# A change to a kernel

A Trainium2 kernel in Tile. Each change is traced through the code before it is run; then its result is given, and at the end why.

## The inputs

From the reference program:

~~~python
kernel_name = 'mk_recurrent_d1_jaxref_r4_7b965c'
~~~

The reference program's inputs, by name, type and shape:

~~~text
L0_attn_x: float32 [4, 1024, 256]
L0_attn_time_mix_k: float32 [256]
L0_attn_time_mix_v: float32 [256]
L0_attn_time_mix_r: float32 [256]
L0_attn_time_decay: float32 [256]
L0_attn_time_first: float32 [256]
L0_attn_Wk: float32 [256, 256]
L0_attn_Wv: float32 [256, 256]
L0_attn_Wr: float32 [256, 256]
L0_attn_Wo: float32 [256, 256]
L0_attn_ln_w: float32 [256]
L0_attn_ln_b: float32 [256]
L0_ffn_router_weight: float32 [8, 256]
L0_ffn_correction_bias: float32 [8]
L0_ffn_w_gate: float32 [8, 256, 128]
L0_ffn_w_up: float32 [8, 256, 128]
L0_ffn_w_down: float32 [8, 128, 256]
L0_ffn_sw_gate: float32 [256, 128]
L0_ffn_sw_up: float32 [256, 128]
L0_ffn_sw_down: float32 [128, 256]
~~~

## The kernel

This version passes the check below. Parts that the changes do not touch are left out, as marked.

~~~python
from contextlib import ExitStack
import concourse.bass as bass
import concourse.tile as tile
from concourse import mybir
from concourse.bass import ds, ts
from concourse.masks import make_identity
from concourse._compat import with_exitstack
F32 = mybir.dt.float32
I32 = mybir.dt.int32
AF = mybir.ActivationFunctionType
ALU = mybir.AluOpType
AX = mybir.AxisListType
ENG = mybir.EngineType
EPS = 1e-05
MK, MV, MR, DECAY, FIRST, LNW, LNB = range(7)
LOW = -1e30
ORDER = [
    ("norm", 0, 1, 1), ("norm", 1, 1, 4), ("rates",), ("squares", 0), ("turn_xn", 0, 0), ("turn_xn", 0, 1),
    ("shared_in", 0, 0), ("shared_in", 0, 1), ("shared_turn", 0), ("norm", 2, 2, 8), ("load_x", 4), ("load_x", 5),
    ("load_x", 6), ("load_x", 7), ("blank",), ("squares", 1), ("turn_xn", 1, 0), ("turn_xn", 1, 1),
    ("shared_in", 1, 0), ("shared_in", 1, 1), ("shared_turn", 1), ("norm2", 0, 2), ("choose", 0), ("place", 0),
# ... lines 22 to 84 stand in the diff
    ctx: ExitStack,
    tc: tile.TileContext,
    x: bass.AP,
    vecs: bass.AP,
    WkT: bass.AP,
    WvT: bass.AP,
    WrT: bass.AP,
    WoT: bass.AP,
    routerT: bass.AP,
# ... lines 94 to 101 left out
):
    nc = tc.nc
    P = 128
    B, T, C = x.shape
    E, _, I = w_gate.shape
    CC = C // P
    G = 512
    NT = G // P
    GPB = T // G
    NG = B * GPB
    NGRP = 2
    EPG = E // NGRP
    K = 2
    BT = T // P
    PAIRS = [(g * EPG + a, g * EPG + a + d) for d in range(1, EPG) for g in range(NGRP) for a in range(EPG - d)]
    PAIRS += [(a, EPG) for a in range(EPG)] + [(0, a) for a in range(EPG + 1, E)]
    NP = len(PAIRS)
# ... lines 119 to 127 stand in the diff
    keep = ctx.enter_context(tc.tile_pool(name="keep", bufs=1))
    tok = ctx.enter_context(tc.tile_pool(name="tok", bufs=2))
    chan = ctx.enter_context(tc.tile_pool(name="chan", bufs=2))
    ffn = ctx.enter_context(tc.tile_pool(name="ffn", bufs=2))
    exp = ctx.enter_context(tc.tile_pool(name="exp", bufs=3))
    small = ctx.enter_context(tc.tile_pool(name="small", bufs=1))
    ps_tr = ctx.enter_context(tc.tile_pool(name="ps_tr", bufs=2, space=bass.MemoryType.PSUM))
    ps_mm = ctx.enter_context(tc.tile_pool(name="ps_mm", bufs=4, space=bass.MemoryType.PSUM))
    ps_dn = ctx.enter_context(tc.tile_pool(name="ps_dn", bufs=2, space=bass.MemoryType.PSUM))
# ... lines 137 to 142 stand in the diff
    chains = {}
    def follow(inst, loose=False):
        last, since = chains.get(inst.ins.engine, (None, []))
        for other in [last] if loose or not since else since:
            if other is not None:
                tc.add_manual_dep(
                    inst.ins, other.ins.name,
                    mybir.DependencyInfo(mybir.DependencyClass.NoSync, mybir.DependencyReason.DATA),
                    reason="order of the queue",
                )
        chains[inst.ins.engine] = (last, since + [inst]) if loose else (inst, [])
        return inst
    state = {g: {} for g in range(NG)}
    def load_x(g, parts=1):
        b, h = divmod(g, GPB)
        xg = keep.tile([P, NT, CW], F32, tag=f"xn{g}", name=f"xn_{g}")
        for i in range(parts):
            n = slice(i * NT // parts, (i + 1) * NT // parts)
            rows = slice(h * G + n.start * P, h * G + n.stop * P)
            follow(nc.sync.dma_start(xg[:, n, :C], x[b, rows, :].rearrange("(n p) c -> p n c", p=P)))
        state[g]["xn"] = xg
    load_x(0, NT)
    for g in range(1, 4):
        load_x(g)
    vec = const.tile([P, CC, 7], F32, tag="vec", name="vec")
    nc.scalar.dma_start(vec, vecs)
    cbias = const.tile([P, E], F32, tag="cbias", name="cbias")
    nc.scalar.dma_start(cbias, correction_bias.partition_broadcast(P))
    ident = const.tile([P, P], F32, tag="ident", name="ident")
    make_identity(nc, ident)
    eps_t = const.tile([P, 1], F32, tag="eps", name="eps")
    nc.gpsimd.memset(eps_t, EPS)
    warm = const.tile([P, 1], F32, tag="warm", name="warm")
    nc.scalar.activation(warm, eps_t, AF.Sqrt)
    ones = const.tile([P, P], F32, tag="ones", name="ones")
    nc.gpsimd.memset(ones, 1.0)
    notyet = const.tile([P, P], F32, tag="notyet", name="notyet")
    nc.gpsimd.memset(notyet, -1.0)
    nc.gpsimd.affine_select(
        out=notyet, in_=notyet, pattern=[[-1, P]], compare_op=ALU.is_ge, fill=0.0, base=0, channel_multiplier=1
    )
    rev = const.tile([P, E], F32, tag="rev", name="rev")
    for e in range(E):
        nc.gpsimd.memset(rev[:, e : e + 1], float(E - e))
    pbase = const.tile([P, NP], F32, tag="pbase", name="pbase")
# ... lines 188 to 200 stand in the diff
    trow_i = const.tile([P, 1], I32, tag="trow_i", name="trow_i")
# ... lines 202 to 211 stand in the diff
        t = wts.tile([P, CC, C], F32, tag=name, name=name)
        nc.gpsimd.dma_start(t, w.rearrange("(c p) d -> p c d", p=P))
        return t
    wgu_s = wts.tile([P, CC, 2 * I + E + 1], F32, tag="wgus", name="wgus")
    nc.gpsimd.memset(wgu_s[:, :, 2 * I + E :], 1.0)
    wd_s = wts.tile([P, C], F32, tag="wds", name="wds")
    nc.gpsimd.dma_start(wgu_s[:, :, 0:I], sw_gate.rearrange("(c p) i -> p c i", p=P))
    nc.gpsimd.dma_start(wgu_s[:, :, I : 2 * I], sw_up.rearrange("(c p) i -> p c i", p=P))
    nc.scalar.dma_start(wgu_s[:, :, 2 * I : 2 * I + E], routerT.rearrange("(c p) e -> p c e", p=P))
# ... lines 221 to 223 left out
    wgu = wts.tile([P, E, CC, 2 * I], F32, tag="wgu", name="wgu")
    wd = wts.tile([P, E, C], F32, tag="wd", name="wd")
    for e in range(E):
        follow(nc.sync.dma_start(wgu[:, e, :, 0:I], w_gate[e].rearrange("(c p) i -> p c i", p=P)))
        follow(nc.sync.dma_start(wgu[:, e, :, I : 2 * I], w_up[e].rearrange("(c p) i -> p c i", p=P)))
        follow(nc.sync.dma_start(wd[:, e, :], w_down[e]))
    z = nc.sync.dma_start(xs[NP * REG :, :], zeros)
    apart(z, "xs")
    follow(z, loose=True)
    decay = const.tile([P, CC], F32, tag="decay", name="decay")
    first = const.tile([P, CC], F32, tag="first", name="first")
    def rates():
        nc.scalar.activation(first, vec[:, :, FIRST], AF.Exp)
        nc.scalar.activation(decay, vec[:, :, DECAY], AF.Sigmoid)
    tt = nc.vector.tensor_tensor
    squares_of = {}
    def norm(g, many, step):
        mv = small.tile([P, 4 * NT, nc.vector.BN_AGGR_DIM], F32, tag="mv", name=f"mv_{g}", bufs=2)
        rstd = small.tile([P, 4 * NT], F32, tag="rstd1", name=f"rstd1_{g}", bufs=2)
        xn = [state[g + n // NT]["xn"][:, n % NT, :C] for n in range(many * NT)]
        def scale(lo):
            part = slice(lo, lo + step)
            nc.vector.reciprocal(rstd[:, part], rstd[:, part])
            for n in range(lo, lo + step):
                nc.vector.tensor_scalar(
                    xn[n], xn[n], mv[:, n, 0:1], rstd[:, n : n + 1], ALU.subtract, ALU.mult
                )
        for lo in range(0, many * NT, step):
            for n in range(lo, lo + step):
                st = small.tile([P, nc.vector.BN_STATS_DIM], F32, tag="st", name=f"st_{g}_{n}", bufs=16)
# ... lines 254 to 259 left out
    def squares(g):
# ... lines 261 to 268 left out
    def norm2(g, many):
        b, hb = divmod(g, GPB)
        part = slice(hb * NT, (hb + many) * NT)
        def st(tag, bufs=1):
            return small.tile([P, BT], F32, tag=tag, name=f"{tag}_{g}", bufs=bufs)[:, : many * NT]
# ... lines 274 to 282 left out
    def transposed(src, c, name):
        tr = ps_tr.tile([P, G], F32, tag="tr", name=name)
# ... lines 285 to 287 left out
    def turn_xn(g, c):
# ... lines 289 to 291 left out
    def norm2_out(g):
# ... lines 293 to 299 left out
    def turn_xt(g, c):
# ... lines 301 to 306 left out
        tr = transposed(state[g]["xt"], c, f"trt_{g}_{c}")
# ... lines 308 to 311 left out
    def diff(g):
# ... lines 313 to 316 left out
    carry = {}
    route_of, scores_of, raw_of = {}, {}, {}
    def choose(b):
        sc = scores_of[b] = small.tile([P, BT, E], F32, tag="sc", name=f"sc_{b}", bufs=2)
        nc.scalar.activation(sc, raw_of[b][:, :, :E], AF.Sigmoid)
        def st(shape, tag, dtype=F32):
            return small.tile([P, *shape], dtype, tag=tag, name=f"{tag}_{b}")
# ... lines 324 to 330 left out
        hi, lo = st([BT * NGRP, 2], "hi"), st([BT * NGRP, 2], "lo")
# ... lines 332 to 364 left out
        pair = keep.tile([P, NP, BT], F32, tag=f"pair{b}", name=f"pair_{b}")
        in_grp = sel.rearrange("p (g k) n -> p g k n", g=NGRP)
        lo = 0
# ... lines 368 to 382 left out
        if b:
            tt(upto, upto, carry[b - 1][:, :, BT - 1 : BT].to_broadcast([P, NP, BT]), ALU.add)
        carry[b] = upto
        route_of[b] = {"hot": hot, "rank": rank, "pair": pair, "upto": upto}
    def place(b):
        sc = scores_of[b]
        hot, rank, pair, upto = (route_of[b][key] for key in ("hot", "rank", "pair", "upto"))
        def st(shape, tag, dtype=F32):
            return small.tile([P, *shape], dtype, tag=tag, name=f"{tag}_{b}")
        pos = ps_tr.tile([P, G], F32, tag="tr", name=f"pos_{b}")
        pos_en = pos[:, : NP * BT]
        nc.tensor.matmul(pos_en, notyet, pair.rearrange("p e n -> p (e n)"), start=True, stop=False)
        nc.tensor.matmul(pos_en, ones, upto.rearrange("p e n -> p (e n)"), start=False, stop=True)
        row = st([NP, BT], "row")
        tt(row, pos_en.rearrange("p (e n) -> p e n", e=NP), pbase.unsqueeze(2).to_broadcast([P, NP, BT]), ALU.add)
        tt(row, row, pair, ALU.mult)
        at = keep.tile([P, BT], F32, tag=f"at{b}", name=f"at_{b}")
        nc.vector.tensor_reduce(at, row.rearrange("p e n -> p n e"), AX.X, ALU.add)
        idx = keep.tile([P, BT], I32, tag=f"idx{b}", name=f"idx_{b}")
        nc.vector.tensor_copy(idx, at)
        route_of[b]["at"] = at
        both = st([K, BT, E], "both")
        tt(both, hot, sc.unsqueeze(1).to_broadcast([P, K, BT, E]), ALU.mult)
        w = st([K, BT], "w")
        nc.vector.tensor_reduce(w, both, AX.X, ALU.add)
        den = st([BT], "den")
        tt(den, w[:, 0], w[:, 1], ALU.add)
        nc.vector.tensor_scalar(den, den, 1e-20, None, ALU.add)
        nc.vector.reciprocal(den, den)
        tt(w, w, den.unsqueeze(1).to_broadcast([P, K, BT]), ALU.mult)
        by, swap = st([BT], "by"), st([BT], "swap")
        tt(swap, rank[:, 1], rank[:, 0], ALU.is_gt)
        tt(by, w[:, 1], w[:, 0], ALU.subtract)
        tt(by, by, swap, ALU.mult)
        for i in range(GPB):
            xn, n = state[b * GPB + i]["xn"], ts(i, NT)
            tt(xn[:, :, C], w[:, 0, n], by[:, n], ALU.add)
            tt(xn[:, :, C + 1], w[:, 1, n], by[:, n], ALU.subtract)
        for n in range(BT):
            xn = state[b * GPB + n // NT]["xn"]
            put = nc.gpsimd.indirect_dma_start(
                out=xs[:, :], out_offset=bass.IndirectOffsetOnAxis(ap=idx[:, n : n + 1], axis=0),
# ... lines 425 to 519 stand in the diff
        tr = ps_tr.tile([P, CC, 2, P], F32, tag="tr", name=f"tre_{u}")
        for c in range(CC):
            for j in range(2):
                nc.tensor.transpose(tr[:, c, j, :], p["xe"][:, j, ts(c, P)], ident)
        p["xeT"] = exp.tile([P, CC, 2, P], F32, tag="xeT", name=f"xeT_{u}", bufs=2)
        nc.scalar.copy(p["xeT"], tr)
    def tile_in(u, j):
        p = pairs[u]
        gu = ps_mm.tile([P, K, 2 * I], F32, tag="mm", name=f"gu_{u}_{j}")
# ... lines 529 to 533 left out
        if j == 0:
            p["act"] = exp.tile([P, 2, K, I], F32, tag="act", name=f"act_{u}", bufs=2)
        act = p["act"][:, j]
        nc.scalar.activation(act, gu[:, :, 0:I], AF.Silu)
        for k in range(K):
            nc.vector.scalar_tensor_tensor(
                act[:, k, :], act[:, k, :], p["xe"][:, j, C + k : C + k + 1], gu[:, k, I:], ALU.mult, ALU.mult
            )
    def tile_back(u):
        p = pairs[u]
        tr = ps_tr.tile([P, 2, K, P], F32, tag="tr", name=f"trh_{u}")
        for j in range(2):
            for k in range(K):
                nc.tensor.transpose(tr[:, j, k, :], p["act"][:, j, k, :], ident)
        p["hT"] = exp.tile([P, 2, K, P], F32, tag="hT", name=f"hT_{u}", bufs=2)
        nc.scalar.copy(p["hT"], tr)
    def tile_out(u):
        p = pairs[u]
        y = ps_dn.tile([P, 2, C], F32, tag="dn", name=f"ye_{u}")
        for j in range(2):
            for k, e in enumerate(tile_experts(2 * u + j)):
                nc.tensor.matmul(y[:, j, :], p["hT"][:, j, k, :], wd[:, e, :], start=(k == 0), stop=(k == K - 1))
        ye = exp.tile([P, 2, C], F32, tag="ye", name=f"yes_{u}", bufs=2)
# ... lines 557 to 562 stand in the diff
        z = nc.sync.dma_start(
            ys[NSTAT * P :, :].rearrange("(j p) c -> p j c", p=P),
            zeros[:, :C].unsqueeze(1).to_broadcast([P, NTILE - NSTAT, C]),
# ... lines 566 to 578 stand in the diff
                tile_in(u, 0)
                tile_in(u, 1)
                tile_back(u)
                tile_out(u)
    def mix(g, which):
        xtT, d = state[g]["xtT"], state[g]["d"]
        m = chan.tile([P, CC, G], F32, tag=f"mix{which}", name=f"mix{which}_{g}", bufs=1)
        for c in range(CC):
            nc.vector.scalar_tensor_tensor(
                m[:, c, :], d[:, c, :], vec[:, c, which : which + 1], xtT[:, c, 0:G], ALU.mult, ALU.add
            )
        state[g][which] = m
    def project(w, src, dc, name):
        ps = ps_mm.tile([P, G], F32, tag="mm", name=name)
        for c in range(CC):
            nc.tensor.matmul(ps, w[:, c, ts(dc, P)], src[:, c, :], start=(c == 0), stop=(c == CC - 1))
        return ps
    def gate(g):
        r = ffn.tile([P, CC, G], F32, tag="r", name=f"rs_{g}", bufs=1)
        ps = [project(wr, state[g][MR], dc, f"r_{g}_{dc}") for dc in range(CC)]
        for dc in range(CC):
            nc.scalar.activation(r[:, dc, :], ps[dc], AF.Tanh, scale=0.5)
        st = state[g]
        st["r"] = r
        if g % GPB < GPB - 1:
            st["last"] = small.tile([P, CC], F32, tag="last", name=f"last_{g}", bufs=2)
    def recur(g, dc):
        st = state[g]
        if dc == 0:
            st["A"] = chan.tile([P, CC, G], F32, tag="A", name=f"A_{g}", bufs=2)
        k_ps = project(wk, st[MK], dc, f"k_{g}_{dc}")
        S = chan.tile([P, G], F32, tag="S", name=f"S_{g}_{dc}", bufs=2)
        A = st["A"][:, dc, :]
        initial = 0.0 if g % GPB == 0 else state[g - 1]["last"][:, dc : dc + 1]
        nc.vector.tensor_tensor_scan(
            S, decay[:, dc : dc + 1].to_broadcast([P, G]), k_ps, initial, ALU.mult, ALU.add
        )
        if g % GPB < GPB - 1:
            nc.vector.tensor_copy(st["last"][:, dc : dc + 1], S[:, G - 1 : G])
        nc.vector.scalar_tensor_tensor(A, S, first[:, dc : dc + 1], k_ps, ALU.mult, ALU.add)
    def value(g, dc):
        A = state[g]["A"][:, dc, :]
        v_ps = project(wv, state[g][MV], dc, f"v_{g}_{dc}")
        rv = state[g]["r"][:, dc, :]
        nc.vector.scalar_tensor_tensor(rv, rv, 1.0, v_ps, ALU.add, ALU.mult)
        follow(nc.gpsimd.tensor_tensor(A, A, rv, ALU.mult))
    def project_out(g, h):
        A, xn = state[g]["A"], state[g]["xn"]
        ps = ps_dn.tile([P, 2, C], F32, tag="dn", name=f"y_{g}_{h}")
        for j in range(2):
            for c in range(CC):
                nc.tensor.matmul(
                    ps[:, j, :], A[:, c, ts(2 * h + j, P)], wo[:, c, :], start=(c == 0), stop=(c == CC - 1)
                )
        half = xn[:, 2 * h : 2 * h + 2, :C]
        nc.vector.scalar_tensor_tensor(half, ps, 0.5, half, ALU.mult, ALU.add)
    def shared_in(g, half):
        b, hb = divmod(g, GPB)
        st = state[g]
        if half == 0:
            st["hs"] = ffn.tile([P, NT, I], F32, tag="hs", name=f"hs_{g}", bufs=1)
            if hb == 0:
                raw_of[b] = small.tile([P, BT, E + 1], F32, tag="raw", name=f"raw_{b}", bufs=2)
        for n in range(2 * half, 2 * half + 2):
            ps = ps_mm.tile([P, 2 * I + E + 1], F32, tag="mm", name=f"sh_{g}_{n}")
            for c in range(CC):
                nc.tensor.matmul(ps, st["xnT"][:, c, ts(n, P)], wgu_s[:, c, :], start=(c == 0), stop=(c == CC - 1))
# ... lines 646 to 648 left out
            tt(h, h, ps[:, I : 2 * I], ALU.mult)
    def shared_turn(g):
        tr = ps_tr.tile([P, G], F32, tag="tr", name=f"trs_{g}")
        for n in range(NT):
            nc.tensor.transpose(tr[:, ts(n, P)], state[g]["hs"][:, n, :], ident)
        state[g]["hsT"] = keep.tile([P, G], F32, tag=f"hsT{g}", name=f"hsT_{g}")
        nc.scalar.copy(state[g]["hsT"], tr)
    xf = {}
    def final_load(g, half):
        b, hb = divmod(g, GPB)
        rows = slice(hb * G + half * (G // 2), hb * G + (half + 1) * (G // 2))
        xg = tok.tile([P, 2, C], F32, tag="xf", name=f"xf_{g}_{half}", bufs=2)
        follow(nc.sync.dma_start(xg, x[b, rows, :].rearrange("(n p) c -> p n c", p=P)))
        xf[g, half] = xg
    got_of = {}
    def fetch(g, half):
        b, hb = divmod(g, GPB)
# ... lines 666 to 675 stand in the diff
        for j in range(2):
            nc.tensor.matmul(ps[:, j, :], hs[:, ts(2 * half + j, P)], wd_s, start=True, stop=True)
        tt(o, ps, o, ALU.add)
    def final(g, half):
        o, s = got_of[g, half], state[g]["xn"][:, 2 * half : 2 * half + 2, :C]
        nc.scalar.activation(o, o, AF.Silu)
        tt(o, o, s, ALU.mult)
    def store(g, half):
        b, hb = divmod(g, GPB)
        rows = slice(hb * G + half * (G // 2), hb * G + (half + 1) * (G // 2))
        o = got_of.pop((g, half))
        follow(nc.gpsimd.tensor_tensor(o, o, xf.pop((g, half)), ALU.add))
        follow(nc.sync.dma_start(out[b, rows, :].rearrange("(n p) c -> p n c", p=P), o))
# ... lines 689 to 695 stand in the diff
    }
    UNITS["rest"] = rest
    ctx.enter_context(tc.manual_schedule(engines={ENG.PE, ENG.DVE, ENG.Activation}))
    for name, *args in ORDER:
        UNITS[name](*args)
_VECS = ["time_mix_k", "time_mix_v", "time_mix_r", "time_decay", "time_first", "ln_w", "ln_b"]
def kernel(**inputs):
    import numpy as _np
# ... lines 704 to 709 left out
    ins = {
        "x": a["L0_attn_x"],
        "vecs": vecs,
        "WkT": a["L0_attn_Wk"].T,
        "WvT": a["L0_attn_Wv"].T,
        "WrT": a["L0_attn_Wr"].T,
        "WoT": a["L0_attn_Wo"].T,
        "routerT": a["L0_ffn_router_weight"].T,
# ... lines 718 to 727 left out
    for name, v in ins.items():
        v = _np.ascontiguousarray(v)
        arrays[f"in_{name}"] = v
        args.append(nc.dram_tensor(f"in_{name}", v.shape, _mybir.dt.from_np(v.dtype), kind="ExternalInput").ap())
    shape = a["L0_attn_x"].shape
    args.append(nc.dram_tensor("out_0", shape, _mybir.dt.float32, kind="ExternalOutput").ap())
# ... lines 734 to 737 left out
~~~

## The check

Each version is built for the chip and then run in the instruction-level simulator with its race detector on. The run must end, and the outputs must be finite and agree with the reference within bounds. A version can fail by a data race, a semaphore race, a deadlock, NaN or inf, wrong values, a read of memory that it has not written, or a refusal by the build. The simulator fills memory that was never written with NaN and refuses most reads of bytes that still belong to an earlier tile. Tile gives a tile its slot at its first write; tiles of one tag take their slots in the order in which the code first writes them, while other ready work may be reordered; a deadlock over slots is found when the kernel is built.

## Change 1, to the kernel above

~~~diff
--- before.py
+++ after.py
@@ -22,63 +22,66 @@
     ("squares", 2), ("turn_xn", 2, 0), ("turn_xn", 2, 1), ("shared_in", 2, 0), ("shared_in", 2, 1),
     ("shared_turn", 2), ("norm", 4, 4, 16), ("squares", 3), ("turn_xn", 3, 0), ("turn_xn", 3, 1),
     ("shared_in", 3, 0), ("shared_in", 3, 1), ("shared_turn", 3), ("choose", 1), ("place", 1), ("norm2", 2, 2),
-    ("squares", 4), ("turn_xn", 4, 0), ("turn_xn", 4, 1), ("shared_in", 4, 0), ("shared_in", 4, 1),
+    ("plan", 0), ("squares", 4), ("turn_xn", 4, 0), ("turn_xn", 4, 1), ("shared_in", 4, 0), ("shared_in", 4, 1),
     ("shared_turn", 4), ("squares", 5), ("turn_xn", 5, 0), ("turn_xn", 5, 1), ("shared_in", 5, 0),
-    ("shared_in", 5, 1), ("shared_turn", 5), ("choose", 2), ("place", 2), ("norm2", 4, 2), ("squares", 6),
-    ("turn_xn", 6, 0), ("turn_xn", 6, 1), ("shared_in", 6, 0), ("shared_in", 6, 1), ("shared_turn", 6),
-    ("squares", 7), ("turn_xn", 7, 0), ("turn_xn", 7, 1), ("shared_in", 7, 0), ("shared_in", 7, 1),
-    ("shared_turn", 7), ("choose", 3), ("place", 3), ("norm2", 6, 2), ("norm2_out", 0), ("turn_xt", 0, 0),
-    ("turn_xt", 0, 1), ("diff", 0), ("mix", 0, 2), ("gate", 0), ("mix", 0, 0), ("recur", 0, 0), ("mix", 0, 1),
-    ("value", 0, 0), ("recur", 0, 1), ("value", 0, 1), ("project_out", 0, 0), ("project_out", 0, 1),
-    ("norm2_out", 1), ("turn_xt", 1, 0), ("turn_xt", 1, 1), ("diff", 1), ("mix", 1, 2), ("gate", 1), ("mix", 1, 0),
-    ("recur", 1, 0), ("mix", 1, 1), ("value", 1, 0), ("recur", 1, 1), ("value", 1, 1), ("project_out", 1, 0),
-    ("project_out", 1, 1), ("plan",), ("norm2_out", 2), ("turn_xt", 2, 0), ("turn_xt", 2, 1), ("diff", 2),
-    ("mix", 2, 2), ("gate", 2), ("mix", 2, 0), ("recur", 2, 0), ("mix", 2, 1), ("value", 2, 0), ("recur", 2, 1),
-    ("value", 2, 1), ("project_out", 2, 0), ("project_out", 2, 1), ("tile_load", 0), ("norm2_out", 3),
-    ("turn_xt", 3, 0), ("turn_xt", 3, 1), ("diff", 3), ("tile_load", 1), ("tile_load", 2), ("tile_turn", 0),
-    ("mix", 3, 2), ("gate", 3), ("tile_load", 3), ("tile_turn", 1), ("tile_in", 0, 0), ("tile_in", 0, 1),
-    ("mix", 3, 0), ("recur", 3, 0), ("tile_load", 4), ("tile_turn", 2), ("tile_in", 1, 0), ("tile_in", 1, 1),
-    ("tile_back", 0), ("tile_load", 5), ("tile_turn", 3), ("tile_in", 2, 0), ("tile_in", 2, 1), ("tile_back", 1),
-    ("tile_out", 0), ("mix", 3, 1), ("value", 3, 0), ("tile_load", 6), ("tile_turn", 4), ("tile_in", 3, 0),
-    ("tile_in", 3, 1), ("tile_back", 2), ("tile_out", 1), ("tile_load", 7), ("tile_turn", 5), ("tile_in", 4, 0),
-    ("tile_in", 4, 1), ("tile_back", 3), ("tile_out", 2), ("recur", 3, 1), ("tile_load", 8), ("tile_turn", 6),
-    ("tile_in", 5, 0), ("tile_in", 5, 1), ("tile_back", 4), ("tile_out", 3), ("value", 3, 1), ("tile_load", 9),
-    ("tile_turn", 7), ("tile_in", 6, 0), ("tile_in", 6, 1), ("tile_back", 5), ("tile_out", 4), ("tile_load", 10),
-    ("tile_turn", 8), ("tile_in", 7, 0), ("tile_in", 7, 1), ("tile_back", 6), ("tile_out", 5),
-    ("project_out", 3, 0), ("project_out", 3, 1), ("tile_load", 11), ("tile_turn", 9), ("tile_in", 8, 0),
-    ("tile_in", 8, 1), ("tile_back", 7), ("tile_out", 6), ("tile_load", 12), ("tile_turn", 10), ("tile_in", 9, 0),
-    ("tile_in", 9, 1), ("tile_back", 8), ("tile_out", 7), ("norm2_out", 4), ("turn_xt", 4, 0), ("turn_xt", 4, 1),
-    ("diff", 4), ("tile_load", 13), ("tile_turn", 11), ("tile_in", 10, 0), ("tile_in", 10, 1), ("tile_back", 9),
-    ("tile_out", 8), ("tile_load", 14), ("tile_turn", 12), ("tile_in", 11, 0), ("tile_in", 11, 1),
-    ("tile_back", 10), ("tile_out", 9), ("mix", 4, 2), ("gate", 4), ("tile_load", 15), ("tile_turn", 13),
-    ("tile_in", 12, 0), ("tile_in", 12, 1), ("tile_back", 11), ("tile_out", 10), ("mix", 4, 0), ("recur", 4, 0),
-    ("tile_load", 16), ("tile_turn", 14), ("tile_in", 13, 0), ("tile_in", 13, 1), ("tile_back", 12),
-    ("tile_out", 11), ("tile_turn", 15), ("tile_in", 14, 0), ("tile_in", 14, 1), ("tile_back", 13),
-    ("tile_out", 12), ("mix", 4, 1), ("value", 4, 0), ("tile_turn", 16), ("tile_in", 15, 0), ("tile_in", 15, 1),
-    ("tile_back", 14), ("tile_out", 13), ("tile_in", 16, 0), ("tile_in", 16, 1), ("tile_back", 15),
-    ("tile_out", 14), ("recur", 4, 1), ("tile_back", 16), ("tile_out", 15), ("value", 4, 1), ("tile_out", 16),
-    ("project_out", 4, 0), ("project_out", 4, 1), ("rest",), ("norm2_out", 5), ("turn_xt", 5, 0), ("turn_xt", 5, 1),
-    ("diff", 5), ("final_load", 0, 0), ("fetch", 0, 0), ("shared_out", 0, 0), ("final", 0, 0), ("store", 0, 0),
-    ("mix", 5, 2), ("gate", 5), ("mix", 5, 0), ("recur", 5, 0), ("final_load", 0, 1), ("fetch", 0, 1),
-    ("shared_out", 0, 1), ("final", 0, 1), ("store", 0, 1), ("mix", 5, 1), ("value", 5, 0), ("final_load", 1, 0),
-    ("fetch", 1, 0), ("shared_out", 1, 0), ("final", 1, 0), ("store", 1, 0), ("recur", 5, 1), ("value", 5, 1),
-    ("final_load", 1, 1), ("fetch", 1, 1), ("shared_out", 1, 1), ("final", 1, 1), ("store", 1, 1),
-    ("project_out", 5, 0), ("project_out", 5, 1), ("norm2_out", 6), ("turn_xt", 6, 0), ("turn_xt", 6, 1),
-    ("diff", 6), ("final_load", 2, 0), ("fetch", 2, 0), ("shared_out", 2, 0), ("final", 2, 0), ("store", 2, 0),
-    ("mix", 6, 2), ("gate", 6), ("mix", 6, 0), ("recur", 6, 0), ("final_load", 2, 1), ("fetch", 2, 1),
-    ("shared_out", 2, 1), ("final", 2, 1), ("store", 2, 1), ("mix", 6, 1), ("value", 6, 0), ("final_load", 3, 0),
-    ("fetch", 3, 0), ("shared_out", 3, 0), ("final", 3, 0), ("store", 3, 0), ("recur", 6, 1), ("value", 6, 1),
-    ("final_load", 3, 1), ("fetch", 3, 1), ("shared_out", 3, 1), ("final", 3, 1), ("store", 3, 1),
-    ("project_out", 6, 0), ("project_out", 6, 1), ("norm2_out", 7), ("turn_xt", 7, 0), ("turn_xt", 7, 1),
-    ("diff", 7), ("final_load", 4, 0), ("fetch", 4, 0), ("shared_out", 4, 0), ("final", 4, 0), ("store", 4, 0),
-    ("mix", 7, 2), ("gate", 7), ("mix", 7, 0), ("recur", 7, 0), ("final_load", 4, 1), ("fetch", 4, 1),
-    ("shared_out", 4, 1), ("final", 4, 1), ("store", 4, 1), ("mix", 7, 1), ("value", 7, 0), ("final_load", 5, 0),
-    ("fetch", 5, 0), ("shared_out", 5, 0), ("final", 5, 0), ("store", 5, 0), ("recur", 7, 1), ("value", 7, 1),
-    ("final_load", 5, 1), ("fetch", 5, 1), ("shared_out", 5, 1), ("final", 5, 1), ("store", 5, 1),
-    ("project_out", 7, 0), ("project_out", 7, 1), ("final_load", 6, 0), ("fetch", 6, 0), ("shared_out", 6, 0),
-    ("final", 6, 0), ("store", 6, 0), ("final_load", 6, 1), ("fetch", 6, 1), ("shared_out", 6, 1), ("final", 6, 1),
-    ("store", 6, 1), ("final_load", 7, 0), ("fetch", 7, 0), ("shared_out", 7, 0), ("final", 7, 0), ("store", 7, 0),
-    ("final_load", 7, 1), ("fetch", 7, 1), ("shared_out", 7, 1), ("final", 7, 1), ("store", 7, 1),
+    ("shared_in", 5, 1), ("shared_turn", 5), ("choose", 2), ("place", 2), ("norm2", 4, 2), ("plan", 1),
+    ("squares", 6), ("tile_load", 0), ("turn_xn", 6, 0), ("tile_load", 1), ("turn_xn", 6, 1), ("shared_in", 6, 0),
+    ("tile_load", 2), ("tile_turn", 0), ("shared_in", 6, 1), ("shared_turn", 6), ("tile_load", 3), ("tile_turn", 1),
+    ("tile_in", 0, 0), ("tile_in", 0, 1), ("squares", 7), ("tile_turn", 2), ("tile_in", 1, 0), ("tile_in", 1, 1),
+    ("tile_back", 0), ("turn_xn", 7, 0), ("turn_xn", 7, 1), ("tile_turn", 3), ("tile_in", 2, 0), ("tile_in", 2, 1),
+    ("tile_back", 1), ("tile_out", 0), ("shared_in", 7, 0), ("shared_in", 7, 1), ("tile_in", 3, 0),
+    ("tile_in", 3, 1), ("tile_back", 2), ("tile_out", 1), ("shared_turn", 7), ("tile_back", 3), ("tile_out", 2),
+    ("choose", 3), ("place", 3), ("tile_out", 3), ("norm2", 6, 2), ("plan", 2), ("tile_load", 4), ("norm2_out", 0),
+    ("turn_xt", 0, 0), ("turn_xt", 0, 1), ("diff", 0), ("tile_load", 5), ("mix", 0, 2), ("gate", 0),
+    ("tile_load", 6), ("tile_turn", 4), ("mix", 0, 0), ("recur", 0, 0), ("tile_load", 7), ("tile_turn", 5),
+    ("tile_in", 4, 0), ("tile_in", 4, 1), ("tile_turn", 6), ("tile_in", 5, 0), ("tile_in", 5, 1), ("tile_back", 4),
+    ("mix", 0, 1), ("value", 0, 0), ("tile_turn", 7), ("tile_in", 6, 0), ("tile_in", 6, 1), ("tile_back", 5),
+    ("tile_out", 4), ("recur", 0, 1), ("tile_in", 7, 0), ("tile_in", 7, 1), ("tile_back", 6), ("tile_out", 5),
+    ("value", 0, 1), ("tile_back", 7), ("tile_out", 6), ("project_out", 0, 0), ("project_out", 0, 1),
+    ("tile_out", 7), ("norm2_out", 1), ("turn_xt", 1, 0), ("turn_xt", 1, 1), ("diff", 1), ("tile_load", 8),
+    ("mix", 1, 2), ("gate", 1), ("mix", 1, 0), ("recur", 1, 0), ("tile_load", 9), ("mix", 1, 1), ("value", 1, 0),
+    ("recur", 1, 1), ("tile_load", 10), ("tile_turn", 8), ("value", 1, 1), ("project_out", 1, 0),
+    ("project_out", 1, 1), ("tile_load", 11), ("tile_turn", 9), ("tile_in", 8, 0), ("tile_in", 8, 1),
+    ("norm2_out", 2), ("turn_xt", 2, 0), ("turn_xt", 2, 1), ("diff", 2), ("mix", 2, 2), ("gate", 2),
+    ("tile_load", 12), ("tile_turn", 10), ("tile_in", 9, 0), ("tile_in", 9, 1), ("tile_back", 8), ("mix", 2, 0),
+    ("recur", 2, 0), ("mix", 2, 1), ("value", 2, 0), ("tile_load", 13), ("tile_turn", 11), ("tile_in", 10, 0),
+    ("tile_in", 10, 1), ("tile_back", 9), ("tile_out", 8), ("recur", 2, 1), ("value", 2, 1), ("tile_load", 14),
+    ("tile_turn", 12), ("tile_in", 11, 0), ("tile_in", 11, 1), ("tile_back", 10), ("tile_out", 9),
+    ("project_out", 2, 0), ("project_out", 2, 1), ("norm2_out", 3), ("turn_xt", 3, 0), ("turn_xt", 3, 1),
+    ("diff", 3), ("tile_load", 15), ("tile_turn", 13), ("tile_in", 12, 0), ("tile_in", 12, 1), ("tile_back", 11),
+    ("tile_out", 10), ("mix", 3, 2), ("gate", 3), ("mix", 3, 0), ("recur", 3, 0), ("tile_load", 16),
+    ("tile_turn", 14), ("tile_in", 13, 0), ("tile_in", 13, 1), ("tile_back", 12), ("tile_out", 11), ("mix", 3, 1),
+    ("value", 3, 0), ("recur", 3, 1), ("tile_load", 17), ("tile_turn", 15), ("tile_in", 14, 0), ("tile_in", 14, 1),
+    ("tile_back", 13), ("tile_out", 12), ("value", 3, 1), ("project_out", 3, 0), ("project_out", 3, 1),
+    ("tile_load", 18), ("tile_turn", 16), ("tile_in", 15, 0), ("tile_in", 15, 1), ("tile_back", 14),
+    ("tile_out", 13), ("norm2_out", 4), ("turn_xt", 4, 0), ("turn_xt", 4, 1), ("diff", 4), ("mix", 4, 2),
+    ("gate", 4), ("tile_turn", 17), ("tile_in", 16, 0), ("tile_in", 16, 1), ("tile_back", 15), ("tile_out", 14),
+    ("mix", 4, 0), ("recur", 4, 0), ("mix", 4, 1), ("value", 4, 0), ("tile_turn", 18), ("tile_in", 17, 0),
+    ("tile_in", 17, 1), ("tile_back", 16), ("tile_out", 15), ("recur", 4, 1), ("value", 4, 1), ("tile_in", 18, 0),
+    ("tile_in", 18, 1), ("tile_back", 17), ("tile_out", 16), ("project_out", 4, 0), ("project_out", 4, 1),
+    ("backs", 0), ("tile_back", 18), ("tile_out", 17), ("backs", 1), ("backs", 2), ("tile_out", 18), ("backs", 3),
+    ("rest",), ("norm2_out", 5), ("turn_xt", 5, 0), ("turn_xt", 5, 1), ("diff", 5), ("final_load", 0, 0),
+    ("fetch", 0, 0), ("shared_out", 0, 0), ("final", 0, 0), ("store", 0, 0), ("mix", 5, 2), ("gate", 5),
+    ("mix", 5, 0), ("recur", 5, 0), ("final_load", 0, 1), ("fetch", 0, 1), ("shared_out", 0, 1), ("final", 0, 1),
+    ("store", 0, 1), ("mix", 5, 1), ("value", 5, 0), ("final_load", 1, 0), ("fetch", 1, 0), ("shared_out", 1, 0),
+    ("final", 1, 0), ("store", 1, 0), ("recur", 5, 1), ("value", 5, 1), ("final_load", 1, 1), ("fetch", 1, 1),
+    ("shared_out", 1, 1), ("final", 1, 1), ("store", 1, 1), ("project_out", 5, 0), ("project_out", 5, 1),
+    ("norm2_out", 6), ("turn_xt", 6, 0), ("turn_xt", 6, 1), ("diff", 6), ("final_load", 2, 0), ("fetch", 2, 0),
+    ("shared_out", 2, 0), ("final", 2, 0), ("store", 2, 0), ("mix", 6, 2), ("gate", 6), ("mix", 6, 0),
+    ("recur", 6, 0), ("final_load", 2, 1), ("fetch", 2, 1), ("shared_out", 2, 1), ("final", 2, 1), ("store", 2, 1),
+    ("mix", 6, 1), ("value", 6, 0), ("final_load", 3, 0), ("fetch", 3, 0), ("shared_out", 3, 0), ("final", 3, 0),
+    ("store", 3, 0), ("recur", 6, 1), ("value", 6, 1), ("final_load", 3, 1), ("fetch", 3, 1), ("shared_out", 3, 1),
+    ("final", 3, 1), ("store", 3, 1), ("project_out", 6, 0), ("project_out", 6, 1), ("norm2_out", 7),
+    ("turn_xt", 7, 0), ("turn_xt", 7, 1), ("diff", 7), ("final_load", 4, 0), ("fetch", 4, 0), ("shared_out", 4, 0),
+    ("final", 4, 0), ("store", 4, 0), ("mix", 7, 2), ("gate", 7), ("mix", 7, 0), ("recur", 7, 0),
+    ("final_load", 4, 1), ("fetch", 4, 1), ("shared_out", 4, 1), ("final", 4, 1), ("store", 4, 1), ("mix", 7, 1),
+    ("value", 7, 0), ("final_load", 5, 0), ("fetch", 5, 0), ("shared_out", 5, 0), ("final", 5, 0), ("store", 5, 0),
+    ("recur", 7, 1), ("value", 7, 1), ("final_load", 5, 1), ("fetch", 5, 1), ("shared_out", 5, 1), ("final", 5, 1),
+    ("store", 5, 1), ("project_out", 7, 0), ("project_out", 7, 1), ("final_load", 6, 0), ("fetch", 6, 0),
+    ("shared_out", 6, 0), ("final", 6, 0), ("store", 6, 0), ("final_load", 6, 1), ("fetch", 6, 1),
+    ("shared_out", 6, 1), ("final", 6, 1), ("store", 6, 1), ("final_load", 7, 0), ("fetch", 7, 0),
+    ("shared_out", 7, 0), ("final", 7, 0), ("store", 7, 0), ("final_load", 7, 1), ("fetch", 7, 1),
+    ("shared_out", 7, 1), ("final", 7, 1), ("store", 7, 1),
 ]
 @with_exitstack
 def rwkv_times_moe_kernel(
@@ -119,9 +122,15 @@
     CW = C + K
     REG = B * T + P
     NROW = NP * REG + P
-    NTILE = B * T // P + NP - 1
-    NSTAT = B * T // P + 2
-    assert NTILE <= P and NTILE % 2 == 0 and NSTAT % 2 == 0
+    STAGES = ((2, 8), (3, 8), (B, 22))
+    NS = len(STAGES)
+    SLOT0 = [sum(n for _, n in STAGES[:s]) for s in range(NS + 1)]
+    full = -(-(STAGES[-2][0] * T - NP * (P - 1)) // P)
+    LAST = (B * T // P + NP - 1 - min(full, min(n for _, n in STAGES)) + 1) // 2 * 2
+    NSLOT = [n for _, n in STAGES[:-1]] + [LAST]
+    NTILE = SLOT0[NS - 1] + LAST
+    NSTAT = SLOT0[NS]
+    assert max(NSLOT) <= P and all(n % 2 == 0 for _, n in STAGES) and NTILE > NSTAT
     assert C == 2 * P and I == P and EPG == 4 and T % G == 0 and GPB == 2 and B > 1
     const = ctx.enter_context(tc.tile_pool(name="const", bufs=1))
     wts = ctx.enter_context(tc.tile_pool(name="wts", bufs=1))
@@ -137,6 +146,18 @@
     dram = ctx.enter_context(tc.tile_pool(name="dram", bufs=1, space=bass.MemoryType.DRAM))
     xs = dram.tile([NROW, CW], F32, tag="xs", name="xs")
     ys = dram.tile([NTILE * P, C], F32, tag="ys", name="ys")
+    def unlike(inst, group, others):
+        for other in others:
+            tc.declare_no_dep(inst.ins, group=other, reason="rows of their own")
+        tc.add_to_no_dep_group(group, inst.ins)
+    written = {}
+    def after(inst, key):
+        for other in written.get(key, []):
+            tc.add_manual_dep(
+                inst.ins, other,
+                mybir.DependencyInfo(mybir.DependencyClass.Sync, mybir.DependencyReason.DATA),
+                reason="all rows are written",
+            )
     def apart(inst, group):
         tc.declare_no_dep(inst.ins, group=group, reason="rows of their own")
         tc.add_to_no_dep_group(group, inst.ins)
@@ -188,13 +209,13 @@
     pbase_i = const.tile([P, NP], I32, tag="pbase_i", name="pbase_i")
     nc.gpsimd.iota(pbase_i, pattern=[[REG, NP]], base=0, channel_multiplier=0)
     nc.gpsimd.tensor_copy(pbase, pbase_i)
-    step_by = const.tile([P, 1 + K, NP], F32, tag="step_by", name="step_by")
+    step_by = const.tile([P, K, NP], F32, tag="step_by", name="step_by")
     nc.gpsimd.memset(step_by, 1.0)
     for p in range(NP):
         for k in range(K):
             by = PAIRS[p + 1][k] - PAIRS[p][k] if p + 1 < NP else 0
             if by != 1:
-                nc.gpsimd.memset(step_by[:, 1 + k, p : p + 1], float(by))
+                nc.gpsimd.memset(step_by[:, k, p : p + 1], float(by))
     goes_on = const.tile([P, NP, BT], F32, tag="goes_on", name="goes_on")
     nc.gpsimd.memset(goes_on, 1.0)
     nc.gpsimd.memset(goes_on[:, :, 0:1], 0.0)
@@ -202,10 +223,12 @@
     nc.gpsimd.iota(trow_i, pattern=[[0, 1]], base=0, channel_multiplier=P)
     trow = const.tile([P, 1], F32, tag="trow", name="trow")
     nc.gpsimd.tensor_copy(trow, trow_i)
-    tile_rows_i = const.tile([1, NTILE], I32, tag="tile_rows_i", name="tile_rows_i")
-    nc.gpsimd.iota(tile_rows_i, pattern=[[P, NTILE]], base=0, channel_multiplier=0)
-    tile_rows = const.tile([1, NTILE], F32, tag="tile_rows", name="tile_rows")
-    nc.gpsimd.tensor_copy(tile_rows, tile_rows_i)
+    first_of = const.tile([P, 1], F32, tag="first_of", name="first_of")
+    nc.gpsimd.memset(first_of, 0.0)
+    nc.gpsimd.affine_select(
+        out=first_of, in_=first_of, pattern=[[0, 1]], compare_op=ALU.is_ge, fill=1.0, base=1, channel_multiplier=-1
+    )
+    assert PAIRS[0] == (0, 1)
     zeros = const.tile([P, CW], F32, tag="zeros", name="zeros")
     nc.gpsimd.memset(zeros, 0.0)
     def load_square(name, w):
@@ -425,95 +448,125 @@
                 in_=xn[:, n % NT, :], in_offset=None,
             )
             apart(put, "xs")
+            unlike(put, f"puts{b}", [f"loads{s}" for s in range(NS) if STAGES[s][0] <= b])
+            written.setdefault(f"puts{b}", []).append(put.ins.name)
             follow(put, loose=True)
     tile_vals = {}
-    def plan():
-        def st(shape, tag, parts=P, dtype=F32):
-            return small.tile([parts, *shape], dtype, tag=tag, name=tag)
-        cnt = ps_tr.tile([P, G], F32, tag="tr", name="cnt")
-        nc.tensor.matmul(cnt[:, :NP], ones, carry[B - 1][:, :, BT - 1], start=True, stop=True)
+    done_of = [None] * (NS + 1)
+    offs = keep.tile([P, 2 * NS - 1, NP], F32, tag="offs", name="offs")
+    def plan(s):
+        last, n_slot = s == NS - 1, NSLOT[s]
+        def st(shape, tag, parts=P, dtype=F32, bufs=1):
+            return small.tile([parts, *shape], dtype, tag=tag, name=f"{tag}_{s}", bufs=bufs)
+        cnt = ps_tr.tile([P, G], F32, tag="tr", name=f"cnt_{s}")
+        nc.tensor.matmul(cnt[:, :NP], ones, carry[STAGES[s][0] - 1][:, :, BT - 1], start=True, stop=True)
         up_i = st([NP], "up_i", dtype=I32)
-        nc.vector.tensor_scalar(up_i, cnt[:, :NP], float(P - 1), None, ALU.add)
+        nc.vector.tensor_scalar(up_i, cnt[:, :NP], float(P - 1 if last else 0), None, ALU.add)
         nc.vector.tensor_scalar(up_i, up_i, -P, None, ALU.bitwise_and)
-        whole, ends = st([NP], "whole"), st([NP], "ends")
-        nc.vector.tensor_copy(whole, up_i)
-        nc.vector.tensor_tensor_scan(ends, ones[:, :NP], whole, 0.0, ALU.mult, ALU.add)
-        vals = keep.tile([1, 3 * NTILE + NP + 1], I32, tag="vals", name="vals")
-        tt(vals[:, 3 * NTILE : 3 * NTILE + NP], cnt[0:1, :NP], pbase[0:1], ALU.add)
-        nc.vector.tensor_copy(vals[:, 3 * NTILE + NP :], ends[0:1, NP - 1 : NP])
-        past = st([NP], "past")
-        nc.vector.tensor_scalar(past, ends, trow, None, ALU.is_le)
-        sums, of = st([1 + K, NP], "sums"), st([2 + K], "of")
-        tt(sums, step_by, past.unsqueeze(1).to_broadcast([P, 1 + K, NP]), ALU.mult)
-        nc.vector.tensor_reduce(of[:, : 1 + K], sums, AX.X, ALU.add)
-        tt(past, past, ends, ALU.mult)
-        nc.vector.tensor_reduce(of[:, 1 + K :], past, AX.X, ALU.max)
-        turned = ps_tr.tile([P, G], F32, tag="tr", name="turned")
-        for i in range(2 + K):
-            nc.tensor.matmul(turned[0:1, ts(i, P)], of[:, i : i + 1], ident, start=True, stop=True)
-        begun = turned[0:1, (1 + K) * P : (1 + K) * P + NTILE]
-        rows = st([NTILE], "rows", 1)
-        nc.vector.scalar_tensor_tensor(rows, turned[0:1, :NTILE], float(REG), tile_rows, ALU.mult, ALU.add)
-        tt(rows, rows, begun, ALU.subtract)
-        nc.vector.tensor_scalar(vals[:, :NTILE], rows, float(NP * REG), None, ALU.min)
-        who = vals[:, NTILE : 3 * NTILE].rearrange("p (t k) -> p t k", k=K)
-        for k in range(K):
-            nc.vector.tensor_scalar(who[:, :, k], turned[0:1, (1 + k) * P : (1 + k) * P + NTILE], float(PAIRS[0][k]), None, ALU.add)
-        shift = st([NP], "shift")
-        tt(shift, ends, whole, ALU.subtract)
-        tt(shift, shift, pbase, ALU.subtract)
-        for b in range(B):
-            r = route_of[b]
-            moved = st([NP, BT], "row")
-            tt(moved, r["pair"], shift.unsqueeze(2).to_broadcast([P, NP, BT]), ALU.mult)
-            by = st([BT], "by")
-            nc.vector.tensor_reduce(by, moved.rearrange("p e n -> p n e"), AX.X, ALU.add)
-            back = keep.tile([P, BT], I32, tag=f"back{b}", name=f"back_{b}")
-            tt(back, by, r["at"], ALU.add)
-            r["back"] = back
+        whole, ends = st([NP], "whole"), st([NP + 1], "ends")
+        if s == 0:
+            nc.vector.tensor_copy(whole, up_i)
+        else:
+            tt(whole, up_i, done_of[s], ALU.subtract)
+        nc.vector.memset(ends[:, 0:1], 0.0)
+        nc.vector.tensor_tensor_scan(ends[:, 1:], ones[:, :NP], whole, 0.0, ALU.mult, ALU.add)
+        if not last:
+            nc.vector.tensor_scalar(ends[:, 1:], ends[:, 1:], float(n_slot * P), None, ALU.min)
+        to_row = st([NP + 1], "to_row")
+        nc.vector.memset(to_row[:, NP:], float(NP * REG))
+        tt(to_row[:, :NP], pbase, ends[:, :NP], ALU.subtract)
+        if s:
+            tt(to_row[:, :NP], to_row[:, :NP], done_of[s], ALU.add)
+        past, sums, of = st([NP], "past"), st([1 + K, NP], "sums"), st([1 + K], "of")
+        nc.vector.tensor_scalar(past, ends[:, 1:], trow, None, ALU.is_le)
+        tt(sums[:, 0], to_row[:, 1:], to_row[:, :NP], ALU.subtract)
+        tt(sums[:, 0], sums[:, 0], past, ALU.mult)
+        tt(sums[:, 1:], step_by, past.unsqueeze(1).to_broadcast([P, K, NP]), ALU.mult)
+        nc.vector.tensor_reduce(of, sums, AX.X, ALU.add)
+        nc.vector.tensor_scalar(of[:, 0:1], of[:, 0:1], to_row[:, 0:1], trow, ALU.add, ALU.add)
+        nc.vector.tensor_scalar(of[:, 0:1], of[:, 0:1], float(NP * REG), None, ALU.min)
+        turned = ps_tr.tile([P, G], F32, tag="tr", name=f"turned_{s}")
+        nc.tensor.transpose(turned[: 1 + K, :P], of, ident)
+        vals = keep.tile([1 + K, n_slot], I32, tag=f"vals{s}", name=f"vals_{s}")
+        nc.vector.tensor_scalar(vals, turned[: 1 + K, :n_slot], first_of[: 1 + K], None, ALU.add)
+        tile_vals[s] = vals
+        mine = offs[:, 2 * s - 1 if s else 0]
+        nc.vector.tensor_scalar(mine, to_row[:, :NP], -1.0, float(SLOT0[s] * P), ALU.mult, ALU.add)
+        if s:
+            tt(offs[:, 2 * s], pbase, done_of[s], ALU.add)
+        if not last:
+            done = done_of[s + 1] = small.tile([P, NP], F32, tag="done", name=f"done_{s}", bufs=2)
+            tt(done, ends[:, 1:], ends[:, :NP], ALU.subtract)
+            if s:
+                tt(done, done, done_of[s], ALU.add)
+            return
+        behind_i = keep.tile([1, NP + 1], I32, tag="behind", name="behind")
+        tt(behind_i[:, :NP], cnt[0:1, :NP], pbase[0:1], ALU.add)
+        nc.vector.tensor_copy(behind_i[:, NP:], ends[0:1, NP:])
+        tile_vals["behind"] = behind_i
         for lo in range(0, NP, 8):
             n = min(8, NP - lo)
             _, behind = nc.values_load_multi_w_load_instructions(
-                vals[0:1, 3 * NTILE + lo : 3 * NTILE + lo + n], engines=[ENG.SP], min_val=0, max_val=NP * REG - P,
+                behind_i[0:1, lo : lo + n], engines=[ENG.SP], min_val=0, max_val=NP * REG - P,
                 skip_runtime_bounds_check_because="p * REG plus a count of at most REG - 128",
             )
             for e in range(n):
                 z = nc.sync.dma_start(xs[ds(behind[e], P), :], zeros)
                 apart(z, "xs")
+                unlike(z, "fills", [f"loads{i}" for i in range(NS - 1)])
+                written.setdefault("fills", []).append(z.ins.name)
                 follow(z, loose=True)
-        tile_vals["all"] = vals
+    def backs(b):
+        r = route_of[b]
+        n = 2 * NS - 1
+        moved = small.tile([P, n, BT, NP], F32, tag="moved", name=f"moved_{b}")
+        tt(
+            moved, offs.unsqueeze(2).to_broadcast([P, n, BT, NP]),
+            r["pair"].rearrange("p e n -> p n e").unsqueeze(1).to_broadcast([P, n, BT, NP]), ALU.mult,
+        )
+        by = small.tile([P, n, BT], F32, tag="by5", name=f"by5_{b}")
+        nc.vector.tensor_reduce(by, moved, AX.X, ALU.add)
+        got = by[:, 0]
+        for s in range(1, NS):
+            on = small.tile([P, BT], F32, tag="on", name=f"on_{b}_{s}")
+            tt(on, r["at"], by[:, 2 * s], ALU.is_ge)
+            tt(by[:, 2 * s - 1], by[:, 2 * s - 1], got, ALU.subtract)
+            tt(on, on, by[:, 2 * s - 1], ALU.mult)
+            tt(got, got, on, ALU.add)
+        back = keep.tile([P, BT], I32, tag=f"back{b}", name=f"back_{b}")
+        tt(back, got, r["at"], ALU.add)
+        r["back"] = back
     NLOAD = 8
     regs = {}
-    def tile_values(t):
-        vals, part = tile_vals["all"], t // NLOAD
-        if part not in regs:
+    def stage_of(t):
+        return max(s for s in range(NS) if SLOT0[s] <= t)
+    def tile_values(t, what, engine, most):
+        s = stage_of(t)
+        part = (t - SLOT0[s]) // NLOAD
+        key = s, part, what
+        if key not in regs:
             lo = part * NLOAD
-            n = min(NLOAD, NTILE - lo)
-            _, rows = nc.values_load_multi_w_load_instructions(
-                vals[0:1, lo : lo + n], engines=[ENG.SP], min_val=0, max_val=NROW - P,
-                skip_runtime_bounds_check_because="a tile of a region, or the zero rows behind them",
-            )
-            regs[part] = rows
-        return regs[part][t % NLOAD]
-    who_regs = {}
+            _, got = nc.values_load_multi_w_load_instructions(
+                tile_vals[s][what : what + 1, lo : min(lo + NLOAD, NSLOT[s])], engines=[engine], min_val=0, max_val=most,
+                skip_runtime_bounds_check_because="a tile of a region or the zero rows behind them; an expert",
+            )
+            regs[key] = got
+        return regs[key][(t - SLOT0[s]) % NLOAD]
     def tile_experts(t):
-        vals, half = tile_vals["all"], NLOAD // K
-        part = t // half
-        if part not in who_regs:
-            lo = NTILE + part * NLOAD
-            n = min(NLOAD, 3 * NTILE - lo)
-            _, who = nc.values_load_multi_w_load_instructions(
-                vals[0:1, lo : lo + n], engines=[ENG.PE], min_val=0, max_val=E - 1,
-                skip_runtime_bounds_check_because="one of a pair's experts",
-            )
-            who_regs[part] = who
-        return who_regs[part][K * (t % half) : K * (t % half) + K]
+        return [tile_values(t, 1 + k, ENG.PE, E - 1) for k in range(K)]
     pairs = {}
     def tile_load(u):
         xe = exp.tile([P, 2, CW], F32, tag="xe", name=f"xe_{u}", bufs=4)
         for j in range(2):
-            row = tile_values(2 * u + j)
-            follow(nc.sync.dma_start(xe[:, j, :], xs[ds(row, P), :]))
+            row = tile_values(2 * u + j, 0, ENG.SP, NROW - P)
+            s = stage_of(2 * u + j)
+            got = nc.sync.dma_start(xe[:, j, :], xs[ds(row, P), :])
+            unlike(got, f"loads{s}", [f"puts{b}" for b in range(STAGES[s][0], B)] + ["fills"] * (s < NS - 1))
+            for b in range(STAGES[s][0]):
+                after(got, f"puts{b}")
+            if s == NS - 1:
+                after(got, "fills")
+            follow(got)
         pairs[u] = {"xe": xe}
     def tile_turn(u):
         p = pairs[u]
@@ -557,6 +610,8 @@
         nc.scalar.copy(ye, y)
         put = nc.sync.dma_start(ys[ts(u, 2 * P), :].rearrange("(j p) c -> p j c", p=P), ye)
         apart(put, "ys")
+        if not tc.in_control_flow:
+            written.setdefault("ys", []).append(put.ins.name)
         follow(put, loose=True)
         del pairs[u]
     def blank():
@@ -566,13 +621,12 @@
         )
         follow(z)
     def rest():
-        last = 3 * NTILE + NP
         rows = nc.values_load(
-            tile_vals["all"][0:1, last : last + 1], engines=[ENG.SP, ENG.PE, ENG.DVE, ENG.Activation],
-            min_val=0, max_val=NTILE * P,
+            tile_vals["behind"][0:1, NP : NP + 1], engines=[ENG.SP, ENG.PE, ENG.DVE, ENG.Activation],
+            min_val=0, max_val=LAST * P,
             skip_runtime_bounds_check_because="whole tiles of all pairs",
         )
-        with tc.If(rows > NSTAT * P, preferred_fallthrough_block=False):
+        with tc.If(rows > STAGES[-1][1] * P, preferred_fallthrough_block=False):
             for u in range(NSTAT // 2, NTILE // 2):
                 tile_load(u)
                 tile_turn(u)
@@ -666,10 +720,11 @@
         got = got_of[g, half] = exp.tile([P, 2, C], F32, tag="got", name=f"got_{g}_{half}", bufs=6)
         for j in range(2):
             n = hb * NT + 2 * half + j
-            follow(nc.gpsimd.indirect_dma_start(
+            get = follow(nc.gpsimd.indirect_dma_start(
                 out=got[:, j, :], out_offset=None, in_=ys[:, :],
                 in_offset=bass.IndirectOffsetOnAxis(ap=route_of[b]["back"][:, n : n + 1], axis=0),
             ))
+            after(get, "ys")
     def shared_out(g, half):
         hs, o = state[g]["hsT"], got_of[g, half]
         ps = ps_dn.tile([P, 2, C], F32, tag="dn", name=f"dn_{g}_{half}")
@@ -689,7 +744,7 @@
     UNITS = {
         f.__name__: f
         for f in (
-            rates, load_x, norm, squares, turn_xn, shared_in, shared_turn, shared_out, choose, place, plan, norm2, norm2_out, turn_xt,
+            rates, load_x, norm, squares, turn_xn, shared_in, shared_turn, shared_out, choose, place, plan, backs, norm2, norm2_out, turn_xt,
             diff, mix, gate, recur, value, project_out, tile_load, tile_turn, tile_in, tile_back, tile_out,
             blank, final_load, fetch, final, store,
         )
~~~

### Trace

1. The diff in order.
   - ORDER: `plan` becomes `("plan", 0..2)`, placed after places 1, 2 and 3. Tile units 0..18 replace 0..16 and begin before batch 3 is placed. `("backs", b)` comes before `rest`.
   - Constants: `STAGES`, `SLOT0`, `LAST`, `NSLOT`, `NTILE`, `NSTAT`.
   - `unlike`, `after` and `written`: no-dependency groups, plus manual Sync edges.
   - `step_by` loses its first row; `first_of` replaces `tile_rows`.
   - `place`: puts join groups `puts{b}`.
   - `plan(s)` is rewritten. New tiles: `offs`, `vals{s}`, `done`, `behind`, `to_row`.
   - `backs` adds `moved`, `by5`, `on`.
   - `tile_values`, `tile_experts` and `tile_load` go by stage. `tile_out`, `rest` and `fetch` are adapted.

2. Sizes. ORDER's groups 0..7 with `GPB == 2` give B = 4, T = 1024, BT = 8, E = 8. PAIRS counts 12 + 4 + 3, so NP = 19. REG = 4224 and NP·REG = 80256. SLOT0 = [0, 8, 16, 38]. `full` = ceil((3072 − 2413)/128) = 6, so LAST = (32 + 18 − 6 + 1)//2·2 = 44, NTILE = 60, NSTAT = 38. ORDER runs units 0..18, which is 38 tiles, and `rest` runs units 19..29. Every assert holds.

3. Can the last stage need more than 44 tiles? Rounded up, all pairs take at most floor((4096 + 2413)/128) = 50 tiles. Stages 0 and 1 take min(8, f2), then min(8, f3 − taken), where f3 ≥ 6. The sum is at least 6, leaving at most 44. It fits.

4. Row formula. For slot t in pair p, `past` holds p ones, so the first sum is `to_row[p] - to_row[0]`. Adding `to_row[:, 0:1]` and `trow` gives pbase[p] + done[p] − ends[p] + 128t. First trip (s = 0, t = 0) lands on the first pair with a whole tile. A slot beyond all ends gives 80256 + 128t, cut to 80256, the zero rows. With ends clamped to 1024, slot 7 has trow 896 < 1024 and is still live. All values are integers below 2^24, exact in VectorE's fp32.

5. Experts. Summing `step_by` over `past` gives PAIRS[p][k] − PAIRS[0][k]; the last step is 0, so a dead slot names (0, 7), in range. `first_of` uses 1 − p ≥ 0: partitions 0 and 1 keep 0, partition 2 gets 1. PAIRS[0] is (0, 1), asserted. The transpose puts row, expert 0 and expert 1 on partitions 0..2, matching `what` = 0, 1, 2. Its fp32 output occupies 512 bytes per partition of one bank.

6. Do early stages read rows not yet placed? For s < 2 the mask rounds down (`P - 1 if last else 0`), so only whole tiles of batches already counted are used. Puts of later batches go to positions at or beyond the count, fills to 128 rows beyond the final count. Thus `puts2`, `puts3` and `fills` are disjoint from stage 0's rows, and `puts3` and `fills` from stage 1's. The declared exemptions match exactly these sets.

7. The ordering that remains: stage s loads get `after(got, f"puts{b}")` for b < 2, 3, 4, and stage 2 also gets `after(got, "fills")`. These are Sync edges; queue order alone would not do, since the Trainium skill states that a DMA reading what an earlier one wrote needs the first one's completion semaphore. The zero-row write `z` is in "xs" alone, and no load declares "xs" as exempt, so the tracker still sees that pair. `written` for puts 0..2 is filled in code before the loads that name them.

8. `offs` rows: plan 0 writes row 0, plan 1 rows 1 and 2, plan 2 rows 3 and 4. All five are written before `backs`. A token at `at` takes stage 0's shift, replaced where `at >= pbase + done`; the result is SLOT0·128 + ends + pos − done, the inverse of step 4. The final sum is below 60·128.

9. Is `backs`' multiply legal? Operands have free patterns of [5, 8, 19]: three free dims. The Trainium skill gives tensor_tensor three 3-D patterns and takes partitions from dim 0 separately, so it fits. `tt(whole, up_i, done_of[s], ...)` mixes int32 and fp32; integer operands are converted to fp32, per the skill.

10. Slots. `xe` has 4: `tile_load 4` follows `tile_in 0, 1`, load 8 follows in 4, load 18 follows in 14. `xeT` has 2: turn 2 follows in 0, turn 10 follows in 8, turn 18 follows in 16. `act` has 2: in 2 follows back 0, in 8 follows back 6, in 18 follows back 16. `hT` has 2: back 2 follows out 0, back 8 follows out 6, back 18 follows out 16. `ps_tr`: `cnt` and `turned` together fill its two slots, and nothing else asks for one until plan's reads end. `small` tags are reused only after same-call readers. No cycle appears.

11. Could the SP queue block itself? Loads 0..3 wait for plan 0 and puts 0, 1, all earlier in code. The fills wait for plan 2, which needs DVE and PE work earlier in code. Load 4 follows the fills and outs 0..3; load 8 waits for puts 3 and the fills. Every edge points backward.

12. `choose` keeps `upto` in unseen lines. Plan 0 reads `carry[1]` before choose 2 and plan 1 reads `carry[2]` before choose 3, so each reads the newest one.

13. `rest`: 19 units leave slots 38..59. Stage 2 part 2 (slots 32..39) is loaded before the If; the last part is min(48, 44) − 40 = 4 values. The condition `rows > 22·128` matches the static share. `blank` zeroes 22 tiles outside group "ys", so it stays ordered. `fetch` adds edges for static puts; puts inside the If remain with the tracker because `fetch` declares no exemption.

14. Space and registers: growth is about 3 KiB for `moved` plus small items; the total cannot be formed from printed lines. PE holds up to 16 expert values per part, two parts overlapping, where it previously held 8 per part; no printed limit decides this.

15. Forecast: no fault follows from the printed lines. The riskiest new access is the early load `xs[ds(row, P), :]` running beside later puts, closed by rounding down with `bitwise_and` and by `after(got, f"puts{b}")`. Remaining doubt lies in the builder's handling of the groups, space and register count. A pass is expected.

Verdict before the run: it passes the check (chance of passing: 73 in 100).

### Result

The version passed the check.

## Why change 1 passed

A near version failed with a data race:

~~~text
RaceCondition: Single-core race (core 0)
READ(xs_90) without proper synchronization with prior op WRITE(xs_90) that updates DMASW7_49 to 16, but this READ only waited on DMASW7_49 >= 0. Both are SDMA packets (numbered per (queue, engine) ring, over the whole run, in the order their producers registered them): prior is packet #7 on SWDGE queue 0 (qPoolDynamic) engine 0; current is packets on HWDGE queue of SP (qSPDynamicHW) engines 0,1,2,3,4,5,6,7,8,9,10,11,12,13,14,15 (#37 on engine 0): different DMA queues, and nothing but a waited semaphore orders packets across queues. Remedy: wait the earlier DMA's semaphore before issuing the la [cut]
[cut]
~~~

From that version to this one:

~~~diff
--- before.py
+++ after.py
@@ -151,4 +151,12 @@
             tc.declare_no_dep(inst.ins, group=other, reason="rows of their own")
         tc.add_to_no_dep_group(group, inst.ins)
+    written = {}
+    def after(inst, key):
+        for other in written.get(key, []):
+            tc.add_manual_dep(
+                inst.ins, other,
+                mybir.DependencyInfo(mybir.DependencyClass.Sync, mybir.DependencyReason.DATA),
+                reason="all rows are written",
+            )
     def apart(inst, group):
         tc.declare_no_dep(inst.ins, group=group, reason="rows of their own")
@@ -442,4 +450,5 @@
             apart(put, "xs")
             unlike(put, f"puts{b}", [f"loads{s}" for s in range(NS) if STAGES[s][0] <= b])
+            written.setdefault(f"puts{b}", []).append(put.ins.name)
             follow(put, loose=True)
     tile_vals = {}
@@ -506,4 +515,5 @@
                 apart(z, "xs")
                 unlike(z, "fills", [f"loads{i}" for i in range(NS - 1)])
+                written.setdefault("fills", []).append(z.ins.name)
                 follow(z, loose=True)
     def backs(b):
@@ -553,4 +563,8 @@
             got = nc.sync.dma_start(xe[:, j, :], xs[ds(row, P), :])
             unlike(got, f"loads{s}", [f"puts{b}" for b in range(STAGES[s][0], B)] + ["fills"] * (s < NS - 1))
+            for b in range(STAGES[s][0]):
+                after(got, f"puts{b}")
+            if s == NS - 1:
+                after(got, "fills")
             follow(got)
         pairs[u] = {"xe": xe}
@@ -597,4 +611,6 @@
         put = nc.sync.dma_start(ys[ts(u, 2 * P), :].rearrange("(j p) c -> p j c", p=P), ye)
         apart(put, "ys")
+        if not tc.in_control_flow:
+            written.setdefault("ys", []).append(put.ins.name)
         follow(put, loose=True)
         del pairs[u]
@@ -705,8 +721,9 @@
         for j in range(2):
             n = hb * NT + 2 * half + j
-            follow(nc.gpsimd.indirect_dma_start(
+            get = follow(nc.gpsimd.indirect_dma_start(
                 out=got[:, j, :], out_offset=None, in_=ys[:, :],
                 in_offset=bass.IndirectOffsetOnAxis(ap=route_of[b]["back"][:, n : n + 1], axis=0),
             ))
+            after(get, "ys")
     def shared_out(g, half):
         hs, o = state[g]["hsT"], got_of[g, half]
~~~

The change lets `tile_load` read `xs` while later batches still scatter into it. It is most exposed at `got = nc.sync.dma_start(xe[:, j, :], xs[ds(row, P), :])`.

Two things must hold. Rows counted as ready must exclude rows still being written; rounding down with `bitwise_and` for the stages before the last does that. And each load must wait for every put that could have filled its rows; `for b in range(STAGES[s][0]): after(got, f"puts{b}")` does that.

The near version kept the `unlike` exemptions but had neither `after` nor `written`. Its message shows a read on `qSPDynamicHW` that only waited on `DMASW7_49 >= 0`, against a write on `qPoolDynamic` that raises it to 16. The message names neither line, but in the printed lines only the indirect puts in `place` write `xs` from the Pool queue, and only `tile_load` reads `xs`. So the automatic tracking left a needed edge out; how is not printed.

The rule comes from the message (only a waited semaphore orders packets across queues) and the Trainium skill's DMA page: a DMA that reads what another wrote needs that one's completion semaphore first. A missing wait would therefore matter on a chip too; not run there. The `fills` and `ys` edges follow the same pattern; no run shows them missing alone.

The trace in hindsight. Step 7 decided it, with the Sync edges, and step 6 with the row sets; the cause is the right one.

One step is false. Step 10: "`small` tags are reused only after same-call readers". `sc` is written in `choose` and read in `place`, and `done` is written in one `plan` and read in the next. They hold because `sc` has `bufs=2`, with `place` 0 before `choose` 2, and `done` has two tiles in two slots.

Steps 7 and 13 rested on a guess, "the tracker still sees that pair" and "remain with the tracker"; the near run shows tracking can miss a needed pair. Step 12 leaned on left-out lines.

The result settles step 14's doubts: the build accepted the space and the registers.

To carry over. When DMA reads of a DRAM tile are moved ahead of some of its writers and pairs are declared independent, check that each read still has a wait on every writer of the rows it does need, not just that the exempted rows are disjoint.
